# A change to a kernel

A Trainium2 kernel in raw Bass. Each change is traced through the code before it is run; then its result is given, and at the end why.

## The inputs

From the reference program:

~~~python
kernel_name = 'mk_metaformer_d2_conv_nchw256_r4_e6bd26'
~~~

The reference program's inputs, by name, type and shape:

~~~text
x: float32 [8, 64, 32, 32]
L0_conv_Wq: float32 [128, 64]
L0_conv_bq: float32 [128]
L0_conv_Wk: float32 [16, 64]
L0_conv_bk: float32 [16]
L0_conv_Wv: float32 [16, 64]
L0_conv_bv: float32 [16]
L0_conv_Wout: float32 [64, 128]
L0_conv_bout: float32 [64]
L0_ffn_Wr: float32 [64, 8]
L0_ffn_br: float32 [8]
L0_ffn_W1: float32 [8, 64, 128]
L0_ffn_b1: float32 [8, 128]
L0_ffn_W2: float32 [8, 128, 64]
L0_ffn_b2: float32 [8, 64]
L0_ffn_gamma: float32 [64]
L0_ffn_beta: float32 [64]
L1_conv_weight: float32 [64, 64, 3, 3]
L1_ffn_gate_w: float32 [64, 8]
L1_ffn_gate_b: float32 [8]
L1_ffn_W1: float32 [8, 64, 128]
L1_ffn_b1: float32 [8, 128]
L1_ffn_W2: float32 [8, 128, 64]
L1_ffn_b2: float32 [8, 64]
~~~

## The kernel

This version passes the check below. Parts that the changes do not touch are left out, as marked.

~~~python
from contextlib import ExitStack
import numpy as np
import concourse.bass as bass
from concourse import mybir
F32 = mybir.dt.float32
F32R = mybir.dt.float32r
I32 = mybir.dt.int32
ALU = mybir.AluOpType
ACT = mybir.ActivationFunctionType
X = mybir.AxisListType.X
B, C, H, W = 8, 64, 32, 32
S = H * W
P = 128
TILES = S // P
PAIRS = B // 2
HEADS, KD = 8, 16
E, F = 8, 128
UNITS = 4 * PAIRS
UT_ = 2
HALF = S // 2
# ... lines 21 to 23 left out
K_ID, K_CEN, K_IC, K_HEAD, K_REV, K_PAIR, K_HL = 0, 128, 256, 512, 520, 528, 530
# ... lines 25 to 27 left out
class Steps:
    def __init__(self, eng, sem, base):
        self.eng, self.sem, self.base, self.n = eng, sem, base, 0
    def done(self, instruction):
        instruction.then_inc(self.sem, 1)
        self.n += 1
    def wait(self):
        self.eng.wait_ge(self.sem, self.base + self.n)
def ge(eng, sem, value):
    if not isinstance(value, int) or value > 0:
        eng.wait_ge(sem, value)
# ... lines 39 to 52 left out
    vec=(
        "a_normalise+1 b_probs f_gated9-1 b_first f_gated10-1 b_second b_weights f_gated11-1 a_sum+2 f_gated12-1 "
        "f_gated13-1 a_ss0+2 f_gated14-1 f_gated15-1 a_zn+2 b_residual+1 b_centre+1 f_gated0 f_gated1 b_ss+1 "
        "a_residual+2 f_gated2 f_gated3 b_normalise+1 f_gated4 a_centre+2 f_gated5 f_gated6 a_ss1+2 b_logits+1 "
        "f_gated7 f_gated8"
    ).split(),
# ... lines 59 to 65 left out
ATTENTION_PLAN = dict(
    pool=(
        "qnorm0 rstd2_2-1 qnorm1 ulo2-1 rstd2_3-1 rstd1_0+1 ulo3-1 rstd1_1+1 rstd2_0 qnorm2 ulo0 rstd2_1 qnorm3 "
        "ulo1"
    ).split(),
    pe=(
# ... lines 72 to 78 stand in the diff
        "sum_squares2_1 query_sum3 key_max+1 normalise2_1 query_max1+1 query_sum0+1 key_norm+1 sum_squares2_2 "
        "query_sum1+1 pick_context+1 normalise2_2 block_diagonal+1 set_layer0+1 set_layer1-1 set_conv "
        "sum_squares2_3 sum_squares1_0+2 query_max2+1 normalise2_3 sum_squares1_1+2 normalise1_0+2 set_bq+2 "
        "query_sum2+1"
    ).split(),
    act=(
# ... lines 85 to 91 stand in the diff
def parts_of(plan):
    for token in plan:
        name = token.rstrip("0123456789").rstrip("+-") if "+" in token or "-" in token else token
# ... lines 95 to 99 left out
def periods(eng, plan, parts):
    def image_exists(name, b, ahead):
        return 0 <= b + ahead < B
    assert sorted(parts) == sorted(name for name, _ in parts_of(plan))
    for b in range(-MOST_AHEAD, MOST_AHEAD):
        period(b, b % 2, plan, parts, image_exists)
    with eng.Fori(0, (B - 2 * MOST_AHEAD) // 2) as i:
        for par in range(2):
            period(eng.snap(2 * i + (MOST_AHEAD + par)), par, plan, parts, lambda name, b, ahead: True)
    for b in range(B - MOST_AHEAD, B + MOST_AHEAD):
        period(b, b % 2, plan, parts, image_exists)
def pair_periods(name, parts):
    parts, plan = dict(parts), ATTENTION_PLAN[name]
    assert sorted(parts) == sorted(name for name, _ in parts_of(plan))
    for p in range(-MOST_AHEAD, PAIRS + MOST_AHEAD):
        period(p, p % 2, plan, parts,
               lambda name, p, ahead: p + ahead == 0 or 0 < p + ahead < PAIRS and not name.startswith("set_"))
def largest(vec, steps, p, n, vals, rev, m, eq, rank, q, onehot):
    wide = [p, n, E]
    steps.wait()
    steps.done(vec.tensor_reduce(m, vals, X, ALU.max))
    steps.wait()
    if n == 1:
        steps.done(vec.scalar_tensor_tensor(rank, vals, m, rev.unsqueeze(1), ALU.is_equal, ALU.mult))
    else:
        steps.done(vec.tensor_tensor(eq, vals, m.unsqueeze(2).broadcast_to(wide), ALU.is_equal))
        steps.wait()
        steps.done(vec.tensor_tensor(rank, eq, rev.unsqueeze(1).broadcast_to(wide), ALU.mult))
    steps.wait()
    steps.done(vec.tensor_reduce(q, rank, X, ALU.max))
    steps.wait()
    steps.done(vec.tensor_tensor(onehot, rank, q.unsqueeze(2).broadcast_to(wide), ALU.is_equal))
def without(vec, steps, rest, first, probs):
    steps.wait()
    steps.done(vec.scalar_tensor_tensor(rest, first, -2.0, probs, ALU.mult, ALU.add))
def build(nc, x, consts, wqb, bq2, wkv, bkv, wout, bout2, wr, br, w1a, b1a, w2ta, b2ta, gammab, betab,
          wconv, wcs, gw, gbb, w1b, b1b, w2b, b2b, selb, out):
    ctx = ExitStack()
    with ctx:
        def sb(name, shape, dt=F32):
            return ctx.enter_context(nc.sbuf_tensor(name, shape, dt))
# ... lines 141 to 144 left out
        K = sb("K", [P, K_N])
        ident = K[:, K_ID:K_ID + P]
        cen = K[:, K_CEN:K_CEN + P]
        ic = K[:, K_IC:K_IC + 256]
# ... lines 149 to 154 left out
        ones = sb("ones", [E, P])
# ... lines 156 to 168 left out
        W1A = sb("W1A", [P, E, 2, F], F32R)
        B1A = sb("B1A", [F, E])
        HB = sb("HB", [F, 2, HALF])
# ... lines 172 to 178 stand in the diff
        WC = sb("WC", [P, 3, 5, C], F32R)
        WCS = W1stage[:, 0:5, :].rearrange("p a n -> p (a n)")[:, 0:C * TAPS]
        CSCALE = sb("CSCALE", [P, 1])
# ... lines 182 to 193 left out
        XC = sb("XC", [P, PAIRS, S])
        T = sb("T", [P, B, TILES, C])
        U = sb("U", [P, B, TILES, C])
        UTR = sb("UTR", [P, B, S], F32R)
        XR = T[:, :, :, :].rearrange("p (q i) t c -> p q (i t c)", i=2)
        usum = sb("usum", [P, B, 4])
# ... lines 200 to 205 left out
        KV = sb("KV", [C, S])
# ... lines 207 to 215 left out
        QS = sb("QS", [P, 2, 512])
# ... lines 217 to 219 left out
        SQ2 = sb("SQ2", [P, 2, 4, C])
# ... lines 221 to 224 left out
        pow_half = sb("pow_half", [P, 2 * TILES])
        u8 = sb("u8", [P, E])
        R = sb("R", [E, 32, E])
# ... lines 228 to 240 stand in the diff
        W2S = sb("W2S", [F, 2, C])
        HA = XC[:, 0:2, :]
        ZA, SQA, ZN, ZG = (tiles(XN[:, k // 2, (k % 2) * HALF:(k % 2 + 1) * HALF]) for k in range(4))
# ... lines 244 to 252 left out
        CV = sb("CV", [P, HALF])
# ... lines 254 to 269 left out
        ZC = QS[:, 1, :]
        OUT = W1stage[0:C, :, :].rearrange("p a n -> p (a n)")
        ps = ctx.enter_context(nc.psum_tensor("ps", [P, 8, HALF], F32))
        s = {name: sem(name) for name in (
            "ld_const", "ld_x0", "ld_x", "ld_att", "ld_ffn0", "ld_conv", "ld_ffn1", "ld_w1b", "ld_sel", "memsets", "set_dve", "set_w2",
            "set_woc", "set_bo", "set_wocev", "set_w2ev", "set_b2ev",
            "x", "centred", "sq1", "ss1", "var1", "rstd1", "xn_tok", "xnT", "xn", "kv_ps", "kv", "kmax", "kexp",
# ... lines 277 to 283 stand in the diff
            "b_elo", "b_eT", "b_et", "b_gate", "b_lg", "b_exp", "b_top", "b_cw", "b_cwT", "b_cwt",
            "f_h", "f_gelu", "f_cw", "f_hg", "f_start", "f_w2", "f_out", "f_stored",
        )}
        block = ctx.enter_context(nc.Block())
# ... lines 288 to 293 stand in the diff
            return ap.bitcast(F32)
        SET_BQ, SET_BO, SET_W1A, SET_SIGNS, SET_CONV, SET_W1B, SET_F1 = 3, 5, 7, 9, 11, 13, 20
        LD_ATT, LD_FFN0, LD_FFN1 = 6 * 16, 8 * 16, 5 * 16
        @block.sync
        def _(sp):
# ... lines 299 to 305 left out
            for dst, src in ((WR[:, :], wr), (BR[:, :], br), (W1stage[:, :, :], w1a), (B1A[:, :], b1a),
                             (W2TA[:, :, :], w2ta), (B2TA[:, :], b2ta), (GAMMA[:, :], gammab), (BETA[:, :], betab)):
                sp.dma_start(dst, src).then_inc(s["ld_ffn0"], 16)
# ... lines 309 to 316 left out
            with sp.Fori(0, B) as b:
                sp.wait_ge(s["f_out"], b + 1)
                sp.dma_start(out[bass.ds(b, 1), :, :].rearrange("a c n -> c (a n)"), OUT).then_inc(s["f_stored"], 16)
            sp.wait_ge(s["f_stored"], 16 * B)
        @block.gpsimd
        def _(pool):
            for tile, value in ((pow_half[:, :], -0.5), (ones[:, :], 1.0), (f32(ones_r[:, :]), 1.0),
# ... lines 324 to 329 left out
                def part(p, par):
                    cols = slice(h * TILES, (h + 1) * TILES)
                    rstd(var1[:, cols], rstd1_[:, cols], TILES, 2 * p + h + 1, "var1", "rstd1")
                return part
            def qnorm(g):
                def part(p, par):
                    n = 4 * p + g
                    pool.wait_ge(s["rqsum"], n + 1)
                    q = QS[:, n % 2, :].rearrange("p (g d) -> p g d", d=KD)
                    pool.tensor_tensor(q, q, rqsum[:, n % 2, :].unsqueeze(2).broadcast_to([P, 32, KD]), ALU.mult)\
                        .then_inc(s["qnorm"], 1)
                return part
            def rstd2_(g):
                def part(p, par):
                    n = 4 * p + g
                    rstd(var2[:, n % 2, :], rstd2[:, n % 2, :], 4, n + 1, "var2", "rstd2")
                return part
            def ulo(g):
                def part(p, par):
                    n, k = 4 * p + g, g % 2
                    pool.wait_ge(s["uhi"], n + 1)
                    hi = f32(US[:, k, :, 0, :]).rearrange("p (j b) c -> p b j c", b=2)
                    lo = US[:, k, :, 1, :].rearrange("p (j b) c -> p b j c", b=2)
                    for i in range(2):
                        ins = pool.tensor_tensor(lo[:, i], U[:, 2 * p + i, UT_ * g:UT_ * g + UT_, :], hi[:, i],
                                                 ALU.subtract)
                    ins.then_inc(s["ulo"], 1)
                return part
            pool.wait_ge(s["memsets"], 1)
            pair_periods("pool", [(f"rstd1_{h}", rstd1(h)) for h in range(2)]
                         + [(f"{name}{g}", part(g)) for g in range(4)
# ... lines 361 to 374 stand in the diff
                rstd(varB[:, :], rstdB[:, :], TILES, b + 1, "b_var", "b_rstd")
            periods(pool, PLAN["pool"], dict(
                [("a_rstd0", a_rstd(0)), ("a_rstd1", a_rstd(1)), ("b_rstd", b_rstd)]))
        @block.tensor
        def _(pe):
            mm = pe.matmul
            def centre(h):
                def part(p, par):
# ... lines 383 to 387 left out
                    for t in range(4 * h, 4 * h + 4):
                        ins = mm(SA[:, t * P:(t + 1) * P], XC[:, p, t * P:(t + 1) * P], cen, start=True, stop=True)
                    ins.then_inc(s["centred"], 1)
                return part
            def xn_to_channels(h):
                def part(p, par):
                    pe.wait_ge(s["xn_tok"], 2 * p + h + 1)
                    for t in range(4 * h, 4 * h + 4):
                        ins = pe.transpose(SA[:, t * P:(t + 1) * P], XNT[:, t, :], ident)
                    ins.then_inc(s["xnT"], 1)
                return part
            def keys_values(h):
                def part(p, par):
                    pe.wait_ge(s["xn"], 2 * p + h + 1)
                    if p == 0:
                        pe.wait_ge(s["ld_att"], LD_ATT)
                    mm(ps[0:C, h, :], WKV[:, :], XN[:, p % 2, h * HALF:(h + 1) * HALF], start=True, stop=True)\
                        .then_inc(s["kv_ps"], 1)
                return part
            def kv_to_tokens(p, par):
                pe.wait_ge(s["kexp"], p + 1)
                for t in range(TILES):
                    ins = pe.transpose(SA[:, t * C:(t + 1) * C], KV[:, t * P:(t + 1) * P], ident[0:C, 0:C])
                ins.then_inc(s["kvT_ps"], 1)
            def context(p, par):
                pe.wait_ge(s["kvT"], p + 1)
                for t in range(TILES):
                    ins = mm(ps[0:32, 1, 0:32], KVT[:, t, 0:32], KVT[:, t, 32:64], start=(t == 0), stop=(t == TILES - 1))
                ins.then_inc(s["ctx"], 1)
            def context_turned(p, par):
# ... lines 418 to 420 left out
            def context_out(p, par):
# ... lines 422 to 428 left out
            def queries(g):
                def part(p, par):
# ... lines 431 to 437 left out
                    if n >= 2:
                        pe.wait_ge(s["qsub"], n - 1)
# ... lines 440 to 447 left out
                def part(p, par):
                    n = 4 * p + g
                    pe.wait_ge(s["qnorm"], n + 1)
                    if n >= 1:
                        pe.wait_ge(s["qT"], n)
                    for r in range(4):
                        ins = pe.transpose(ps[:, QT_BANK, r * P:(r + 1) * P], QS[:, n % 2, r * P:(r + 1) * P], ident)
                    ins.then_inc(s["qT_ps"], 1)
                return part
            def residual(g):
                def part(p, par):
# ... lines 459 to 465 left out
                    mm(a, ones_r[:, :], BOR, start=True, stop=False, skip_group_check=True)
                    for j in range(UT_):
                        t = UT_ * g + j
                        ins = mm(a[:, j * 256:(j + 1) * 256], XC[:, p, t * P:(t + 1) * P], ic, start=False, stop=False,
# ... lines 470 to 472 left out
            def attend(g):
                def part(p, par):
# ... lines 475 to 478 left out
                    for r in range(4):
                        ins = mm(a[:, r * P:(r + 1) * P], QT[:, n % 2, r, :], M[:, p % 2, r % 2, :],
# ... lines 481 to 483 left out
            def u_to_channels(g):
                def part(p, par):
# ... lines 486 to 489 left out
                    for r in range(4):
                        ins = pe.transpose(ps[:, UT_BANK, r * P:(r + 1) * P].bitcast(F32R),
# ... lines 492 to 494 left out
            def set_outputs(p, par):
                pe.wait_ge(s["ld_const"], 16)
# ... lines 497 to 503 stand in the diff
                            ("context_out", context_out)]
# ... lines 505 to 517 stand in the diff
            rp.done(mm(r_ps[0:E, 0:E], u8[:, :], WR[:, :], start=True, stop=True))
            pe.wait_ge(s["router_dve"], RD_P1)
            rp.done(mm(r_ps[0:E, 0:E], ones[:, 0:E], R[:, 1, :], start=True, stop=True))
            pe.wait_ge(s["router_dve"], RD_D2)
            rp.done(mm(ps[:, UT_BANK, 0:4 * B], ones[:, :], D2[:, :, :].rearrange("p b k -> p (b k)"),
                       start=True, stop=True))
            pe.wait_ge(s["router_dve"], RD_WD)
# ... lines 525 to 551 stand in the diff
            def a_z_turned(b, par):
                pe.wait_ge(s["a_zc"], b + 1)
                for j in range(4):
                    ins = pe.transpose(ps[:, A_BANK, j * P:(j + 1) * P], ZC[:, j * P:(j + 1) * P], ident)
                ins.then_inc(s["a_zT"], 1)
            def a_vT(h):
                def part(b, par):
                    pe.wait_ge(s["a_vlo"], b + 1)
                    ge(pe, s["a_img"], 2 * b + h)
                    for j in range(4):
                        ins = pe.transpose(ps[:, V_BANK, j * P:(j + 1) * P].bitcast(F32R),
                                           VS[:, 4 * h + j].rearrange("p k c -> p (k c)"), ident_r[:, :])
                    ins.then_inc(s["a_vT"], 1)
                return part
            def b_conv(k):
                def part(b, par):
                    if k == 0:
                        pe.wait_ge(s["a_img"], 2 * b + 2)
                        ge(pe, s["b_cwt"], 2 * b)
                    for r in range(2 * k, 2 * k + 2):
                        for dx in range(3):
                            ins = mm(ps[:, B_BANK, :],
# ... lines 574 to 579 left out
            def b_to_tokens(b, par):
                pe.wait_ge(s["b_cv"], b + 1)
                for j in range(4):
                    ins = pe.transpose(ps[:, B_BANK, j * P:(j + 1) * P], CV[:, j * P:(j + 1) * P], ident)
                ins.then_inc(s["b_cvT"], 1)
            def b_to_channels(h):
                def part(b, par):
                    pe.wait_ge(s["b_elo"], b + 1)
                    if h == 1:
                        pe.wait_ge(s["b_et"], 2 * b + 1)
                    for j in range(4):
                        ins = pe.transpose(ps[:, B_BANK, j * P:(j + 1) * P].bitcast(F32R),
                                           ES[:, 2 * j + h].rearrange("p k c -> p (k c)"), ident_r[:, :])
                    ins.then_inc(s["b_eT"], 1)
# ... lines 594 to 601 left out
                def part(b, par):
                    pe.wait_ge(s["b_cw"], 2 * (b + 1))
                    if h == 1:
                        pe.wait_ge(s["b_cwt"], 2 * b + 1)
                    for j in range(4):
                        ins = pe.transpose(ps[0:32, B_BANK, j * P:(j + 1) * P].bitcast(F32R),
                                           CWS[:, 4 * h + j].rearrange("p k e -> p (k e)"), ident_r[:, :])
                    ins.then_inc(s["b_cwT"], 1)
# ... lines 610 to 613 left out
                def part(b, par):
                    if m == 0:
                        pe.wait_ge(s["b_cwt"], 2 * (b + 1))
                    ge(pe, s["f_gelu"], 16 * b + m - 1)
                    for w in range(2):
                        ins = mm(ps[:, H_BANK[m % 2], :], W1B[:, e, w, :], ET[:, par, c * HALF:(c + 1) * HALF],
                                 start=(w == 0), stop=(w == 1))
                    ins.then_inc(s["f_h"], 1)
# ... lines 622 to 624 left out
                def part(b, par):
                    ge(pe, s["f_hg"], 16 * b + m - 1)
                    mm(ps[:, CW_BANK[m % 2], :], SEL[:, e, :], CWT[:, par, c * HALF:(c + 1) * HALF],
                       start=True, stop=True).then_inc(s["f_cw"], 1)
# ... lines 629 to 639 left out
                def part(b, par):
                    pe.wait_ge(s["f_hg"], 16 * b + 2 * e + 2)
                    for c in range(2):
                        ins = mm(acc[c * C:(c + 1) * C, :], W2B[:, e, :], HG[:, (2 * e + c) % 4, :],
                                 start=False, stop=(e == E - 1), skip_group_check=True)
                    ins.then_inc(s["f_w2"], 1)
# ... lines 646 to 659 left out
        def _(vec):
            vr = vec.tensor_reduce
            tt = vec.tensor_tensor
            st = steps_of(vec, s["set_dve"])
            def split(hi, lo, whole):
                st.done(vec.tensor_copy(hi, whole))
                st.wait()
                st.done(tt(lo, whole, f32(hi), ALU.subtract))
            def bias_rows(rows, src):
# ... lines 669 to 671 left out
                st.wait()
# ... lines 673 to 683 left out
            def set_layer0(p, par):
                vec.wait_ge(s["ld_ffn0"], LD_FFN0)
                split(W1A[:, :, 0, :], W1A[:, :, 1, :], W1stage[:, :, :])
                assert st.n == SET_W1A
            def set_conv(p, par):
                vec.wait_ge(s["ld_conv"], 16)
                st.done(vec.tensor_scalar(WCstage, WCstage, 0.0, 2.0, ALU.is_gt, ALU.mult))
                st.wait()
# ... lines 692 to 697 left out
                st.wait()
                st.done(vec.tensor_scalar(CSCALE[:, :], CSCALE[:, :], 1.0 / (C * TAPS), None, ALU.mult))
                assert st.n == SET_CONV
            def set_layer1(p, par):
# ... lines 702 to 707 left out
                st.wait()
                vec.wait_ge(s["memsets"], 5)
                st.done(vec.tensor_scalar(B2lo[:, :], B2lo[:, :], hlmask[:, 1:2], None, ALU.mult))
                st.wait()
# ... lines 712 to 716 left out
            def variance(ss, var, eps, k, ss_sem, var_sem):
                vec.wait_ge(s[ss_sem], k)
                vec.tensor_scalar(var, ss, 1.0 / C, eps, ALU.mult, ALU.add).then_inc(s[var_sem], 1)
            def order_rows(h):
                def part(p, par):
                    vec.wait_ge(s["ld_x0" if p == 0 else "ld_x"], 16)
                    vec.tensor_copy(XC[:, p, h * HALF:(h + 1) * HALF].rearrange("p (y x) -> p y x", x=W),
                                    XR[:, p, :].rearrange("p (y h x) -> p h y x", h=2, x=W)[:, h])\
                        .then_inc(s["x"], 1)
                return part
            def sum_squares1(h):
                def part(p, par):
                    vec.wait_ge(s["sq1"], 2 * p + h + 1)
                    cols = slice(h * TILES, (h + 1) * TILES)
                    vr(ss1[:, cols], SQ1[:, 4 * h:4 * h + 4, :].rearrange("p t (b c) -> p (t b) c", b=2), X, ALU.add)\
                        .then_inc(s["ss1"], 1)
                    variance(ss1[:, cols], var1[:, cols], LN_C_EPS, 2 * p + h + 1, "ss1", "var1")
                return part
            def normalise1(h):
                def part(p, par):
                    vec.wait_ge(s["rstd1"], 2 * p + h + 1)
                    tt(XNT[:, 4 * h:4 * h + 4, :].rearrange("p t (b c) -> p (t b) c", b=2), tiles(ps[:, h, :]),
                       rstd1_[:, h * TILES:(h + 1) * TILES].unsqueeze(2).broadcast_to([P, TILES, C]), ALU.mult)\
                        .then_inc(s["xn_tok"], 1)
                return part
            def key_max(p, par):
                vec.wait_ge(s["kv"], 2 * p + 2)
                vr(nkmax[:, :], KV[0:32, :], X, ALU.max, negate=True).then_inc(s["kmax"], 1)
            def key_norm(p, par):
# ... lines 746 to 748 left out
                vec.tensor_scalar(r01[:, :], pairmask, rksum[:, 0:1], None, ALU.mult).then_inc(s["rk"], 1)
            def pick_context(p, par):
# ... lines 751 to 753 left out
                vec.tensor_scalar(Z[:, :, :], own[0], r01[:, 0:1], None, ALU.mult).then_inc(s["z"], 1)
# ... lines 755 to 763 left out
            def query_max(g):
                def part(p, par):
# ... lines 766 to 773 left out
                    tt(QS[:, n % 2, :].rearrange("p (g d) -> p g d", d=KD), q,
                       qmax[:, :].unsqueeze(2).broadcast_to([P, 32, KD]), ALU.subtract).then_inc(s["qsub"], 1)
                return part
            def query_sum(g):
                def part(p, par):
                    n = 4 * p + g
                    vec.wait_ge(s["qexp"], n + 1)
                    ge(vec, s["rqsum"], n)
                    vr(qsum[:, :], QS[:, n % 2, :].rearrange("p (g d) -> p g d", d=KD), X, ALU.add)\
                        .then_inc(s["qsum"], 1)
                    vec.wait_ge(s["qsum"], n + 1)
                    vec.reciprocal(rqsum[:, n % 2, :], qsum[:, :]).then_inc(s["rqsum"], 1)
                return part
            def sum_squares2(g):
                def part(p, par):
                    n = 4 * p + g
                    vec.wait_ge(s["sq2"], n + 1)
                    vr(ss2[:, n % 2, :], SQ2[:, n % 2], X, ALU.add).then_inc(s["ss2"], 1)
                    variance(ss2[:, n % 2, :], var2[:, n % 2, :], LN_T_EPS, n + 1, "ss2", "var2")
                return part
            def normalise2(g):
                def part(p, par):
# ... lines 796 to 807 left out
                    vec.tensor_copy(US[:, k, :, 0, :].rearrange("p (j b) c -> p b j c", b=2),
                                    U[:, 2 * p:2 * p + 2, UT_ * g:UT_ * g + UT_, :]).then_inc(s["uhi"], 1)
# ... lines 810 to 820 left out
            vec.wait_ge(s["uT"], UNITS)
            rd.done(vr(u8[:, :], usum[:, :, :], X, ALU.add))
            assert rd.n == RD_U8
            vec.wait_ge(s["router_pe"], 1)
            rd.done(vec.scalar_tensor_tensor(R[:, 0, :], ps[0:E, QT_BANK, 0:E], 1.0 / S, BR[:, :], ALU.mult, ALU.add))
            def softmax(src, dst, m, a_step):
                rd.wait()
                rd.done(vr(RV[:, m], R[:, src, :], X, ALU.max, negate=True))
                vec.wait_ge(s["router_act"], a_step)
                rd.done(vec.reciprocal(RV[:, m + 2], RV[:, m + 1]))
                rd.wait()
# ... lines 832 to 834 left out
            vec.wait_ge(s["router_pe"], 2)
            rd.done(vec.tensor_scalar(R[:, 3, :], ps[0:E, QT_BANK, 0:E], float(S), CAPACITY, ALU.mult, ALU.max))
            rd.done(vec.tensor_scalar(R[:, 5, :], ps[0:E, QT_BANK, 0:E], float(S), CAPACITY, ALU.mult, ALU.is_gt))
            rd.wait()
            rd.done(vec.reciprocal(R[:, 4, :], R[:, 3, :]))
            rd.wait()
            rd.done(vec.tensor_scalar(R[:, 4, :], R[:, 4, :], CAPACITY, -1.0, ALU.mult, ALU.add))
            rd.wait()
            rd.done(tt(R[:, 4, :], R[:, 4, :], R[:, 5, :], ALU.mult))
            rd.wait()
            rd.done(vec.scalar_tensor_tensor(R[:, 6, :], R[:, 4, :], 1.0, R[:, 1, :], ALU.add, ALU.mult))
# ... lines 846 to 851 left out
            rd.wait()
            rd.done(tt(RV[:, 10], RV[:, 6], RV[:, 7], ALU.subtract))
            assert rd.n == RD_DIFF, rd.n
            vec.wait_ge(s["router_act"], 3)
            rd.done(vec.tensor_scalar(RV[:, 9], RV[:, 8], 1.0, None, ALU.add))
            rd.wait()
            rd.done(vec.reciprocal(vals[:, 0:1], RV[:, 9]))
            rd.wait()
            rd.done(tt(vals[:, 1:2], RV[:, 8], vals[:, 0:1], ALU.mult))
            rd.done(vec.tensor_scalar(vals[:, 2:4], Rq[:, :, 0], -1.0, float(E), ALU.mult, ALU.add))
            rd.wait()
            rd.done(tt(D2[:, :, :], vals[:, :].unsqueeze(1).broadcast_to([E, B, 4]),
                       ident[0:E, 0:B].unsqueeze(2).broadcast_to([E, B, 4]), ALU.mult))
            assert rd.n == RD_D2, rd.n
            rd.done(vec.tensor_scalar(R[:, 11, :], R[:, 8, :], vals[:, 0:1], None, ALU.mult))
            rd.wait()
            rd.done(vec.scalar_tensor_tensor(R[:, 12, :], R[:, 10, :], vals[:, 1:2], R[:, 11, :], ALU.mult, ALU.add))
            assert rd.n == RD_WD, rd.n
            vec.wait_ge(s["router_pe"], 3)
            rd.done(vec.tensor_copy(WI[:, :, :].rearrange("p b k -> p (b k)"), ps[:, UT_BANK, 0:4 * B]))
            rd.wait()
            rd.done(vec.tensor_copy(IDX[:, :].rearrange("p (b k) -> p b k", k=2), WI[0:1, :, 2:4]))
            assert rd.n == RD_IDX, rd.n
            vec.wait_ge(s["router_pe"], 4)
# ... lines 876 to 888 stand in the diff
            def paired(bank):
                return bank.rearrange("p (j h c) -> p j h c", h=2, c=C)
            def by_pairs(tile):
                return tile.rearrange("p (h j) c -> p j h c", h=2)
            def split_tokens(whole, parts, b, hi, lo, read):
                ge(vec, s[read], 2 * b)
                vec.tensor_copy(parts[:, :, 0, :], whole[:, :, :]).then_inc(s[hi], 1)
                vec.wait_ge(s[hi], b + 1)
# ... lines 897 to 903 stand in the diff
                    vec.wait_ge(s["a_sq"], 2 * b + k + 1)
                    vr(ssA[:, :], SQA[:, :, :], X, ALU.add).then_inc(s["a_ss"], 1)
                    variance(ssA[:, :], varA[:, :], (LN_T_EPS, LN_C_EPS)[k], 2 * b + k + 1, "a_ss", "a_var")
                return part
            def a_zn(b, par):
                vec.wait_ge(s["a_rstd"], 2 * b + 1)
                tt(ZN[:, :, :], ZA[:, :, :], bcast(rstdA[:, :]), ALU.mult).then_inc(s["a_zn"], 1)
                vec.wait_ge(s["a_zn"], b + 1)
                tt(ZG, ZN, GAMMA[:, :].unsqueeze(1).broadcast_to([P, TILES, C]), ALU.mult).then_inc(s["a_zg"], 1)
            def a_residual(b, par):
                vec.wait_ge(s["a_zg"], b + 1)
                vec.wait_ge(s["t_beta"], b + 1)
                tt(TA[:, :, :], image(T, b), ZG[:, :, :], ALU.add).then_inc(s["a_t"], 1)
            def a_centre(b, par):
                vec.wait_ge(s["a_t"], b + 1)
                vr(sumA[:, :], TA[:, :, :], X, ALU.add).then_inc(s["a_sum"], 1)
                vec.wait_ge(s["a_sum"], b + 1)
                vec.scalar_tensor_tensor(XA[:, :, :], bcast(sumA[:, :]), -1.0 / C, TA[:, :, :], ALU.mult, ALU.add)\
                    .then_inc(s["a_xc"], 1)
            def a_normalise(b, par):
                vec.wait_ge(s["a_rstd"], 2 * b + 2)
                tt(V[:, :, :], XA[:, :, :], bcast(rstdA[:, :]), ALU.mult).then_inc(s["a_v"], 1)
                vec.wait_ge(s["a_v"], b + 1)
                split_tokens(V, VS, b, "a_vhi", "a_vlo", "a_vT")
            def b_residual(b, par):
                vec.wait_ge(s["b_cvT"], b + 1)
                tt(TF[:, par], by_pairs(TA[:, :, :]), paired(ps[:, B_BANK, :]), ALU.add).then_inc(s["b_t"], 1)
            def b_centre(b, par):
                vec.wait_ge(s["b_t"], b + 1)
                vr(sumB[:, :], TF[:, par].rearrange("p j h c -> p (j h) c"), X, ALU.add).then_inc(s["b_sum"], 1)
                vec.wait_ge(s["b_sum"], b + 1)
                vec.scalar_tensor_tensor(XB[:, :, :], bcast(sumB[:, :]), -1.0 / C,
                                         TF[:, par].rearrange("p j h c -> p (j h) c"), ALU.mult, ALU.add)\
                    .then_inc(s["b_xc"], 1)
            def b_sum_squares(b, par):
                vec.wait_ge(s["b_sq"], b + 1)
                vr(ssB[:, :], SQB[:, :, :], X, ALU.add).then_inc(s["b_ss"], 1)
                variance(ssB[:, :], varB[:, :], LN_T_EPS, b + 1, "b_ss", "b_var")
            def b_normalise(b, par):
                vec.wait_ge(s["b_rstd"], b + 1)
                tt(EN[:, :, :], XB[:, :, :], bcast(rstdB[:, :]), ALU.mult).then_inc(s["b_en"], 1)
                vec.wait_ge(s["b_en"], b + 1)
                split_tokens(EN, ES, b, "b_ehi", "b_elo", "b_eT")
            def b_logits(b, par):
# ... lines 948 to 951 left out
                steps.wait()
                steps.done(tt(G[:, 0], G[:, 0], parts[:, 1], ALU.add))
                steps.wait()
                steps.done(vr(gv[:, 0, :], G[:, 0], X, ALU.max))
                steps.wait()
                steps.done(tt(G[:, 1], G[:, 0], gv[:, 0, :].unsqueeze(2).broadcast_to([P, TILES, E]), ALU.subtract))
            def b_probs(b, par):
# ... lines 959 to 961 left out
                steps.wait()
                steps.done(vec.reciprocal(gv[:, 2, :], gv[:, 1, :]))
                steps.wait()
# ... lines 965 to 972 left out
            def b_weights(b, par):
                steps = steps_of(vec, s["b_top"], 16 * b + 14)
                steps.wait()
                steps.done(tt(G[:, 8], G[:, 5], G[:, 7], ALU.add))
                steps.wait()
                steps.done(tt(G[:, 9], G[:, 8], G[:, 2], ALU.mult))
                steps.wait()
# ... lines 980 to 983 left out
                tt(CWS[:, :, 1::2, :], cw, f32(CWS[:, :, 0::2, :]), ALU.subtract).then_inc(s["b_cw"], 1)
            def f_gated(m):
                def part(b, par):
                    vec.wait_ge(s["f_gelu"], 16 * b + m + 1)
                    vec.wait_ge(s["f_cw"], 16 * b + m + 1)
                    ge(vec, s["f_w2"], 8 * b + m // 2 - 1)
                    tt(HG[:, m % 4, :], HB[:, m % 2, :], ps[:, CW_BANK[m % 2], :], ALU.mult).then_inc(s["f_hg"], 1)
# ... lines 991 to 999 left out
        def _(act):
            av = act.activation
            def square1(h):
                def part(p, par):
                    act.wait_ge(s["centred"], 2 * p + h + 1)
                    av(SQ1[:, 4 * h:4 * h + 4, :].rearrange("p t c -> p (t c)"), ps[:, h, :], ACT.Square)\
                        .then_inc(s["sq1"], 1)
                return part
            def channels1(h):
                def part(p, par):
                    act.wait_ge(s["xnT"], 2 * p + h + 1)
                    if p >= 2:
                        act.wait_ge(s["q_ps"], 4 * (p - 2) + 2 * h + 2)
                    av(XN[:, p % 2, h * HALF:(h + 1) * HALF], ps[:, h, :], ACT.Copy).then_inc(s["xn"], 1)
                return part
            def keys_values(h):
                def part(p, par):
                    act.wait_ge(s["kv_ps"], 2 * p + h + 1)
                    if p >= 1:
                        act.wait_ge(s["kvT_ps"], p)
                    av(KV[:, h * HALF:(h + 1) * HALF], ps[0:C, h, :], ACT.Identity, bias=BKV[:, 0:1])\
                        .then_inc(s["kv"], 1)
# ... lines 1022 to 1026 left out
            def tokens_kv(p, par):
                act.wait_ge(s["kvT_ps"], p + 1)
                av(KVT[:, :, :].rearrange("p t c -> p (t c)"), SA[:, 0:TILES * C], ACT.Copy).then_inc(s["kvT"], 1)
            def outputs(p, par):
# ... lines 1031 to 1033 left out
                av(M[:, p % 2].rearrange("p i n -> p (i n)"), ps[:, 1, 0:2 * P], ACT.Copy).then_inc(s["m"], 1)
            def query_exp(g):
                def part(p, par):
                    n = 4 * p + g
                    act.wait_ge(s["qsub"], n + 1)
                    av(QS[:, n % 2, :], QS[:, n % 2, :], ACT.Exp).then_inc(s["qexp"], 1)
                return part
            def query_channels(g):
                def part(p, par):
                    n = 4 * p + g
                    act.wait_ge(s["qT_ps"], n + 1)
                    if n >= 2:
                        act.wait_ge(s["att"], n - 1)
                    av(QT[:, n % 2].rearrange("p r n -> p (r n)"), ps[:, QT_BANK, :], ACT.Copy).then_inc(s["qT"], 1)
                return part
            def residual(g):
                def part(p, par):
# ... lines 1051 to 1055 left out
                    av(SQ2[:, k], ps[:, AT_BANK[k], :].rearrange("p (r x c) -> p r x c", x=2, c=C)[:, :, 1, :],
                       ACT.Square).then_inc(s["sq2"], 1)
                    for i in range(2):
                        ins = av(T[:, 2 * p + i, UT_ * g:UT_ * g + UT_, :], a[:, :, i, 0, :], ACT.Copy)
                    ins.then_inc(s["t_res"], 1)
                return part
            def u_channels(g):
                def part(p, par):
                    n = 4 * p + g
                    act.wait_ge(s["uT_ps"], n + 1)
                    src = ps[:, UT_BANK, :].rearrange("p (j b n) -> p j b n", j=UT_, b=2)
                    for i in range(2):
                        ins = av(UTR[:, 2 * p + i, UT_ * g * P:UT_ * (g + 1) * P].rearrange("p (j n) -> p j n", n=P),
                                 src[:, :, i, :], ACT.Copy, accum_out=usum[:, 2 * p + i, g:g + 1])
                    ins.then_inc(s["uT"], 1)
                return part
# ... lines 1072 to 1086 stand in the diff
            av(R[:, 7, :], R[:, 6, :], ACT.Exp, bias=RV[:, 3], accum_out=RV[:, 4]).then_inc(s["router_act"], 1)
            act.wait_ge(s["router_dve"], RD_DIFF)
            av(RV[:, 8], RV[:, 10], ACT.Exp, scale=-1.0).then_inc(s["router_act"], 1)
            av(gelu_table[:, :], R[:, 1, 0:1], ACT.Gelu)
            def a_select(b, par):
                ge(act, s["a_z_ps"], b)
# ... lines 1093 to 1113 stand in the diff
                    av(SQA[:, :, :], (ZA, XA)[k][:, :, :], ACT.Square).then_inc(s["a_sq"], 1)
                return part
            def a_image(h):
                def part(b, par):
                    act.wait_ge(s["a_vT"], 2 * b + h + 1)
                    if h == 0:
                        ge(act, s["b_conv"], b - 1)
                    av(VP[:, par, h + 1:h + H:2, 1:W + 1],
                       ps[:, V_BANK, :].rearrange("p (y x) -> p y x", x=W), ACT.Copy).then_inc(s["a_img"], 1)
                return part
            def b_scale(b, par):
                act.wait_ge(s["b_conv"], b + 1)
                av(CV[:, :], ps[:, B_BANK, :], ACT.Copy, scale=CSCALE[:, 0:1]).then_inc(s["b_cv"], 1)
            def b_square(b, par):
                act.wait_ge(s["b_xc"], b + 1)
                av(SQB[:, :, :], XB[:, :, :], ACT.Square).then_inc(s["b_sq"], 1)
            def b_channels(h):
                def part(b, par):
                    act.wait_ge(s["b_eT"], 2 * b + h + 1)
                    av(ET[:, par, h * HALF:(h + 1) * HALF], ps[:, B_BANK, :], ACT.Copy).then_inc(s["b_et"], 1)
                return part
            def b_exp(b, par):
                act.wait_ge(s["b_lg"], 4 * b + 4)
                av(G[:, 1], G[:, 1], ACT.Exp).then_inc(s["b_exp"], 1)
            def b_gates_out(h):
                def part(b, par):
                    act.wait_ge(s["b_cwT"], 2 * b + h + 1)
                    av(CWT[:, par, h * HALF:(h + 1) * HALF], ps[0:32, B_BANK, :], ACT.Copy)\
                        .then_inc(s["b_cwt"], 1)
                return part
            def f_gelu(m):
                def part(b, par):
                    act.wait_ge(s["f_h"], 16 * b + m + 1)
                    ge(act, s["f_hg"], 16 * b + m - 1)
                    av(HB[:, m % 2, :], ps[:, H_BANK[m % 2], :], ACT.Gelu, bias=B1B[:, m // 2:m // 2 + 1])\
                        .then_inc(s["f_gelu"], 1)
                return part
            def f_result(b, par):
                act.wait_ge(s["f_w2"], 8 * b + 8)
                ge(act, s["f_stored"], 16 * b)
                for h in range(2):
                    ins = av(OUT.rearrange("p (y h x) -> p h y x", h=2, x=W)[:, h],
                             ps[h * C:(h + 1) * C, ACC_BANK, :].rearrange("p (y x) -> p y x", x=W), ACT.Copy)
                ins.then_inc(s["f_out"], 1)
            act.wait_ge(s["set_w2ev"], 1)
            act.wait_ge(s["router_dve"], RD_IDX)
            periods(act, PLAN["act"], dict(
                [(f"f_gelu{m}", f_gelu(m)) for m in range(SLOTS)]
                    + [("f_result", f_result), ("a_z_copy", a_z_copy)]
                    + [("a_select", a_select)]
                    + [(f"a_hidden{n}", a_gelu(n)) for n in range(4)]
# ... lines 1165 to 1170 left out
RD_MAX2 = 12
RD_DIFF = RD_MAX2 + 2 + 4 + 1 + 4 + 1
RD_D2 = RD_DIFF + 5
# ... lines 1174 to 1181 stand in the diff
    c = eye - np.float32(1.0 / C)
    k[:, K_ID:K_ID + P] = np.eye(P)
    for i in range(2):
# ... lines 1185 to 1197 left out
def kernel(**inputs):
# ... lines 1199 to 1220 left out
    arrays = dict(
        x=a["x"].reshape(B, C, S), consts=k, wqb=wqb, bq2=bq2, wkv=wkv, bkv=bkv, wout=a["L0_conv_Wout"],
# ... lines 1223 to 1239 left out
~~~

## The check

Each version is built for the chip and then run in the instruction-level simulator with its race detector on. The run must end, and the outputs must be finite and agree with the reference within bounds. A version can fail by a data race, a semaphore race, a deadlock, NaN or inf, wrong values, a read of memory that it has not written, or a refusal by the build. The simulator fills memory that was never written with NaN and refuses most reads of bytes that still belong to an earlier tile.

## Change 1, to the kernel above

~~~diff
--- before.py
+++ after.py
@@ -72,7 +72,7 @@
         "set_outputs+1 residual0 attend0 q_to_channels1 residual1 u_to_channels2-1 xn_to_channels0+1 attend1 "
         "queries0+1 xn_to_channels1+1 u_to_channels3-1 keys_values0+1 q_to_channels2 keys_values1+1 residual2 "
         "attend2 queries1+1 u_to_channels0 q_to_channels3 residual3 kv_to_tokens+1 queries2+1 context+1 "
-        "queries3+1 context_turned+1 attend3 centre0+2 context_out+1 u_to_channels1 q_to_channels0+1 centre1+2"
+        "queries3+1 context_turned+1 set_second-3 attend3 centre0+2 context_out+1 u_to_channels1 q_to_channels0+1 centre1+2"
     ).split(),
     vec=(
         "sum_squares2_0 normalise1_1+1 query_max3 order_rows0+2 normalise2_0 set_bo+1 order_rows1+2 query_max0+1 "
@@ -85,7 +85,7 @@
         "channels1_1+1 query_channels2 keys_values0+1 keys_values1+1 u_channels3-1 residual2 query_exp0+1 "
         "key_exp+1 query_channels3 query_exp1+1 tokens_kv+1 set_outputs+1 square1_0+2 u_channels0 residual3 "
         "outputs+1 u_channels1 query_channels0+1 square1_1+2 query_exp2+1 residual0+1 query_channels1+1 "
-        "channels1_0+2 u_channels2 residual1+1 query_exp3+1"
+        "channels1_0+2 u_channels2 residual1+1 set_second-3 query_exp3+1"
     ).split(),
 )
 MOST_AHEAD = 2
@@ -172,7 +172,7 @@
         W2TA = HB[0:C, :, :].rearrange("p a (e f) -> p (a e) f", f=F)
         W2A = sb("W2A", [F, E, C])
         B2TA = sb("B2TA", [C, E])
-        B2A = sb("B2A", [E, C])
+        B2A = sb("B2A", [E, 2, C])
         GAMMA = sb("GAMMA", [P, C])
         BETA = sb("BETA", [P, C])
         WCstage = W1stage[:, 0:5, :].rearrange("p a n -> p (a n)")[:, 0:TAPS * C].rearrange("p (t c) -> p t c", c=C)
@@ -228,13 +228,11 @@
         RV = sb("RV", [E, 16, 1])
         Rq = sb("Rq", [E, 2, 1])
         vals = sb("vals", [E, 4])
-        D1 = KV[0:E, 0:B * C].rearrange("p (b c) -> p b c", c=C)
         D2 = sb("D2", [E, B, 4])
         wdT = sb("wdT", [E, E])
-        b2row = sb("b2row", [E, C])
+        B2C = sb("B2C", [P, B])
         WI = sb("WI", [P, B, 4])
         IDX = sb("IDX", [1, B * 2], I32)
-        B2A_b = SQ2[:, :, :, :].rearrange("p k r c -> p (k r) c")
         gelu_table = sb("gelu_table", [E, 1])
         W1S = sb("W1S", [P, 2, 2, F], F32R)
         B1S = sb("B1S", [F, 2])
@@ -277,7 +275,7 @@
             "rk", "kvT_ps", "kvT", "ctx", "z", "ctxT", "bd", "m_ps", "m",
             "q_ps", "qmax", "qsub", "qexp", "qsum", "rqsum", "qnorm", "qT_ps", "qT", "at_open", "att", "t_res", "sq2",
             "ss2", "var2", "rstd2", "u", "uhi", "ulo", "uT_ps", "uT",
-            "router_dve", "router_pe", "router_act", "u_biased", "t_beta",
+            "router_dve", "router_pe", "router_act", "t_beta",
             "a_sel", "a_h", "a_gelu", "a_z_ps", "a_zc", "a_zT", "a_z", "a_sq", "a_ss", "a_var", "a_rstd", "a_zn", "a_zg", "a_t",
             "a_sum", "a_xc", "a_v", "a_vhi", "a_vlo", "a_vT", "a_img",
             "b_conv", "b_cv", "b_cvT", "b_t", "b_sum", "b_xc", "b_sq", "b_ss", "b_var", "b_rstd", "b_en", "b_ehi",
@@ -288,6 +286,10 @@
         SA = ps[:, 0:2, :].rearrange("p a n -> p (a n)")
         Q_BANK, QT_BANK, AT_BANK, UT_BANK = (2, 3), 4, (5, 6), 7
         A_BANK, B_BANK, V_BANK, H_BANK, CW_BANK, ACC_BANK = 0, 1, 2, (3, 4), (5, 6), 7
+        def early(b):
+            return isinstance(b, int) and b < MOST_AHEAD
+        def a_bank(n, b):
+            return (H_BANK + CW_BANK)[n] if early(b) else A_BANK
         def image(tile, b):
             return tile[:, bass.ds(b, 1), :, :].rearrange("p a t c -> p (a t) c")
         def f32(ap):
@@ -361,14 +363,10 @@
                             for name, part in (("qnorm", qnorm), ("rstd2_", rstd2_), ("ulo", ulo))])
             pool.wait_ge(s["ld_ffn0"], LD_FFN0)
             pool.wait_ge(s["t_res"], UNITS)
+            pool.wait_ge(s["router_dve"], RD_IDX)
             with pool.Fori(0, B) as b:
                 pool.tensor_tensor(image(T, b), image(T, b), BETA[:, :].unsqueeze(1).broadcast_to([P, TILES, C]),
                                    ALU.add).then_inc(s["t_beta"], 1)
-            pool.wait_ge(s["router_dve"], RD_B2)
-            with pool.Fori(0, B) as b:
-                pool.tensor_tensor(image(U, b), image(U, b),
-                                   B2A_b[:, bass.ds(b, 1), :].broadcast_to([P, TILES, C]),
-                                   ALU.add).then_inc(s["u_biased"], 1)
             def a_rstd(k):
                 return lambda b, par: rstd(varA[:, :], rstdA[:, :], TILES, 2 * b + k + 1, "a_var", "a_rstd")
             def b_rstd(b, par):
@@ -497,7 +495,14 @@
                 pe.wait_ge(s["ld_att"], LD_ATT)
                 mm(ps[:, 6, 0:P], WOUT[:, :], ic[0:C, 0:P], start=True, stop=True).then_inc(s["set_woc"], 1)
                 mm(ps[0:C, 7, 0:P], BOUT2[:, :], ic[0:C, 0:P], start=True, stop=True).then_inc(s["set_bo"], 1)
-            pair_periods("pe", [("set_outputs", set_outputs)] + [(f"{name}{h}", part(h)) for h in range(2) for name, part in (
+            def set_second(p, par):
+                pe.wait_ge(s["ld_ffn0"], LD_FFN0)
+                pe.wait_ge(s["qsub"], UNITS)
+                for e in range(E):
+                    ins = mm(ps[:, Q_BANK[0], e * C:(e + 1) * C], W2TA[:, e, :], ic[0:C, C:P], start=True, stop=True)
+                ins.then_inc(s["set_w2"], 1)
+                mm(ps[0:E, Q_BANK[1], 0:C], B2TA[:, :], ic[0:C, C:P], start=True, stop=True).then_inc(s["set_w2"], 1)
+            pair_periods("pe", [("set_second", set_second), ("set_outputs", set_outputs)] + [(f"{name}{h}", part(h)) for h in range(2) for name, part in (
                                     ("centre", centre), ("xn_to_channels", xn_to_channels),
                                     ("keys_values", keys_values))]
                          + [("kv_to_tokens", kv_to_tokens), ("context", context), ("context_turned", context_turned),
@@ -505,13 +510,7 @@
                          + [(f"{name}{g}", part(g)) for g in range(4) for name, part in (
                              ("queries", queries), ("q_to_channels", q_to_channels), ("residual", residual),
                              ("attend", attend), ("u_to_channels", u_to_channels))])
-            pe.wait_ge(s["ld_ffn0"], LD_FFN0)
             pe.wait_ge(s["qT"], UNITS)
-            pe.wait_ge(s["qsub"], UNITS)
-            for e in range(E):
-                ins = mm(ps[:, Q_BANK[0], e * C:(e + 1) * C], W2TA[:, e, :], ic[0:C, C:P], start=True, stop=True)
-            ins.then_inc(s["set_w2"], 1)
-            mm(ps[0:E, Q_BANK[1], 0:C], B2TA[:, :], ic[0:C, C:P], start=True, stop=True).then_inc(s["set_w2"], 1)
             rp = steps_of(pe, s["router_pe"])
             r_ps = ps[:, QT_BANK, :]
             pe.wait_ge(s["router_dve"], RD_U8)
@@ -525,27 +524,30 @@
             rp.done(pe.transpose(r_ps[0:E, 0:E], R[:, 12, :], ident[0:E, 0:E]))
             pe.wait_ge(s["router_dve"], RD_WDT)
             pe.wait_ge(s["set_b2ev"], 1)
-            rp.done(mm(r_ps[0:E, 0:C], wdT[:, :], B2A[:, :], start=True, stop=True))
-            pe.wait_ge(s["router_dve"], RD_D1)
-            rp.done(mm(r_ps[:, :], ones[:, :], D1[:, :, :].rearrange("p b c -> p (b c)"), start=True, stop=True))
+            rp.done(mm(r_ps[:, 0:B], B2A[:, :, :].rearrange("p h c -> p (h c)"), wdT[:, :], start=True, stop=True))
             def a_hidden(n):
                 def part(b, par):
                     k, c = n // 2, n % 2
-                    if n == 0:
-                        pe.wait_ge(s["a_sel"], 2 * (b + 1))
+                    if c == 0:
+                        pe.wait_ge(s["a_sel"], 4 * b + 2 * k + 1)
+                    if early(b):
+                        ge(pe, s["a_gelu"], 4 * (b - 1) + n + 1)
+                    elif n == 0:
                         ge(pe, s["a_z"], b)
                     else:
                         pe.wait_ge(s["a_gelu"], 4 * b + n)
                     for w in range(2):
-                        ins = mm(ps[:, A_BANK, :], W1S[:, k, w, :],
+                        ins = mm(ps[:, a_bank(n, b), :], W1S[:, k, w, :],
                                  UTR[:, bass.ds(b, 1), c * HALF:(c + 1) * HALF].rearrange("p a n -> p (a n)"),
                                  start=(w == 0), stop=(w == 1))
                     ins.then_inc(s["a_h"], 1)
                 return part
             def a_output(b, par):
-                pe.wait_ge(s["a_gelu"], 4 * b + 4)
+                ge(pe, s["a_z"], b)
                 for k in range(2):
+                    pe.wait_ge(s["a_sel"], 4 * b + 2 * k + 2)
                     for c in range(2):
+                        pe.wait_ge(s["a_gelu"], 4 * b + 2 * k + c + 1)
                         ins = mm(ps[c * C:(c + 1) * C, A_BANK, :], W2S[:, k, :], HA[:, k, c * HALF:(c + 1) * HALF],
                                  start=(k == 0), stop=(k == 1), skip_group_check=True)
                 ins.then_inc(s["a_z_ps"], 1)
@@ -876,13 +878,7 @@
             rd.done(vec.tensor_copy(wdT[:, :], ps[0:E, QT_BANK, 0:E]))
             assert rd.n == RD_WDT, rd.n
             vec.wait_ge(s["router_pe"], 5)
-            rd.done(vec.tensor_copy(b2row[:, :], ps[0:E, QT_BANK, 0:C]))
-            rd.wait()
-            rd.done(tt(D1[:, :, :], b2row[:, :].unsqueeze(1).broadcast_to([E, B, C]),
-                       ident[0:E, 0:B].unsqueeze(2).broadcast_to([E, B, C]), ALU.mult))
-            assert rd.n == RD_D1, rd.n
-            vec.wait_ge(s["router_pe"], 6)
-            rd.done(vec.tensor_copy(B2A_b[:, :, :].rearrange("p b c -> p (b c)"), ps[:, QT_BANK, :]))
+            rd.done(vec.tensor_copy(B2C[:, :], ps[:, QT_BANK, 0:B]))
             assert rd.n == RD_B2, rd.n
             def bcast(col):
                 return col.unsqueeze(2).broadcast_to([P, TILES, C])
@@ -897,7 +893,6 @@
                 tt(parts[:, :, 1, :], whole[:, :, :], f32(parts[:, :, 0, :]), ALU.subtract).then_inc(s[lo], 1)
             def a_sum(b, par):
                 vec.wait_ge(s["a_zT"], b + 1)
-                vec.wait_ge(s["u_biased"], b + 1)
                 tt(by_pairs(ZA), paired(ps[:, A_BANK, :]), by_pairs(image(U, b)), ALU.add).then_inc(s["a_z"], 1)
             def a_sum_squares(k):
                 def part(b, par):
@@ -1072,15 +1067,18 @@
             def set_outputs(p, par):
                 act.wait_ge(s["set_woc"], 1)
                 av(WOC[:, :], ps[:, 6, 0:P], ACT.Copy).then_inc(s["set_wocev"], 1)
-            pair_periods("act", [("set_outputs", set_outputs)] + [(f"{name}{h}", part(h)) for h in range(2) for name, part in (
+            def set_second(p, par):
+                act.wait_ge(s["set_w2"], 2)
+                av(W2A[:, :, :].rearrange("p e c -> p (e c)"), ps[:, Q_BANK[0], :], ACT.Copy).then_inc(s["set_w2ev"], 1)
+                for h in range(2):
+                    ins = av(B2A[:, h, :], ps[0:E, Q_BANK[1], 0:C], ACT.Copy)
+                ins.then_inc(s["set_b2ev"], 1)
+            pair_periods("act", [("set_second", set_second), ("set_outputs", set_outputs)] + [(f"{name}{h}", part(h)) for h in range(2) for name, part in (
                                      ("square1_", square1), ("channels1_", channels1), ("keys_values", keys_values))]
                          + [("key_exp", key_exp), ("tokens_kv", tokens_kv), ("outputs", outputs)]
                          + [(f"{name}{g}", part(g)) for g in range(4) for name, part in (
                              ("query_exp", query_exp), ("query_channels", query_channels), ("residual", residual),
                              ("u_channels", u_channels))])
-            act.wait_ge(s["set_w2"], 2)
-            av(W2A[:, :, :].rearrange("p e c -> p (e c)"), ps[:, Q_BANK[0], :], ACT.Copy).then_inc(s["set_w2ev"], 1)
-            av(B2A[:, :], ps[0:E, Q_BANK[1], 0:C], ACT.Copy).then_inc(s["set_b2ev"], 1)
             act.wait_ge(s["router_dve"], RD_MAX1)
             av(R[:, 1, :], R[:, 0, :], ACT.Exp, bias=RV[:, 0], accum_out=RV[:, 1]).then_inc(s["router_act"], 1)
             act.wait_ge(s["router_dve"], RD_MAX2)
@@ -1093,21 +1091,24 @@
                 for k in range(2):
                     e = act.value_load(IDX[0:1, bass.ds(2 * b + k, 1)], min_val=0, max_val=E - 1)
                     av(W1S[:, k], f32(W1A[:, bass.ds(e, 1), :, :]).rearrange("p a k f -> p (a k) f"), ACT.Copy)
-                    av(B1S[:, k:k + 1], B1A[:, bass.ds(e, 1)], ACT.Copy)
+                    av(B1S[:, k:k + 1], B1A[:, bass.ds(e, 1)], ACT.Copy).then_inc(s["a_sel"], 1)
                     av(W2S[:, k, :], W2A[:, bass.ds(e, 1), :].rearrange("p a c -> p (a c)"), ACT.Copy,
                        scale=WI[:, bass.ds(b, 1), k:k + 1].rearrange("p a k -> p (a k)")).then_inc(s["a_sel"], 1)
             def a_gelu(n):
                 def part(b, par):
                     k, c = n // 2, n % 2
                     if n == 0:
-                        act.wait_ge(s["a_sel"], 2 * (b + 1))
+                        act.wait_ge(s["a_sel"], 4 * (b + 1))
                     act.wait_ge(s["a_h"], 4 * b + n + 1)
-                    av(HA[:, k, c * HALF:(c + 1) * HALF], ps[:, A_BANK, :], ACT.Gelu, bias=B1S[:, k:k + 1])\
+                    av(HA[:, k, c * HALF:(c + 1) * HALF], ps[:, a_bank(n, b), :], ACT.Gelu, bias=B1S[:, k:k + 1])\
                         .then_inc(s["a_gelu"], 1)
                 return part
             def a_z_copy(b, par):
                 act.wait_ge(s["a_z_ps"], b + 1)
-                av(ZC, ps[:, A_BANK, :], ACT.Copy).then_inc(s["a_zc"], 1)
+                if early(b):
+                    act.wait_ge(s["router_dve"], RD_B2)
+                bias = B2C[:, bass.ds(b, 1)]
+                av(ZC, ps[:, A_BANK, :], ACT.Identity, bias=bias).then_inc(s["a_zc"], 1)
             def a_square(k):
                 def part(b, par):
                     act.wait_ge(s[("a_z", "a_xc")[k]], b + 1)
@@ -1174,8 +1175,7 @@
 RD_WD = RD_D2 + 2
 RD_IDX = RD_WD + 2
 RD_WDT = RD_IDX + 1
-RD_D1 = RD_WDT + 2
-RD_B2 = RD_D1 + 1
+RD_B2 = RD_WDT + 1
 def constants():
     k = np.zeros((P, K_N), np.float32)
     eye = np.eye(C, dtype=np.float32)
~~~

### Trace

1. Hunks, in order.
 - Plans: `set_second-3` joins the pe and act lists.
 - `B2A` grows to [E, 2, C]; `D1`, `b2row` and `B2A_b` go; `B2C` [P, 8] arrives; semaphore `u_biased` goes.
 - `early(b)` and `a_bank(n, b)`: banks 3, 4, 5, 6 for b < 2, else bank 0.
 - Pool: the U bias loop goes; the BETA loop waits for `RD_IDX`.
 - PE: `set_second` becomes a part (banks 2, 3); the router's last two matmuls become one into bank 4, columns 0:8; `a_hidden` and `a_output` get new waits.
 - DVE: one copy into `B2C`; `a_sum` loses its `u_biased` wait.
 - ACT: `set_second` part; `a_sel` counts four per image; `a_z_copy` adds `B2C` as bias.
 - Constants: `RD_B2 = RD_WDT + 1`.

2. Does `set_second-3` run exactly once? Pair periods go from -2 to 5, and the existence test gives p + ahead == 0 at p = 3 only, since later values are refused for names starting with `set_`. The name parses to `set_second`, which matches the parts list. It runs once on each engine.

3. Can it deadlock? PE waits for `ld_ffn0`, which DVE's `set_layer0+1` already needs in period -1, and for `qsub` 16. The last `queries` were issued in PE period 2 (`queries3+1`), and DVE's `query_max3` stands near the start of its period 3. ACT's copy of `set_second` comes after `residual3`, which needs PE's `attend3`; that follows PE's `set_second`, which needs nothing from those ACT parts. No cycle appears.

4. Are banks 2 and 3 free for it? `qsub` 16 covers DVE's last read of the query banks. ACT's reads raise `set_w2ev` and `set_b2ev`. The first rewrite of bank 3 is `a_hidden0` at b = 0, after the router's `pe.wait_ge(s["set_b2ev"], 1)`. Closed.

5. Is the new router matmul right? `B2A` viewed as [8, 128] is stationary and `wdT` [8, 8] moves, so the output is [128, 8], the bias per (half, channel) and image. Both halves of `B2A` are written by ACT before `set_b2ev`. It is the fifth `rp.done`, matching DVE's `router_pe` 5, and `RD_B2` is one step after `RD_WDT`. Rows h*64 + c match the rows `a_output` writes, so adding `B2C` in `a_z_copy` replaces the old bias on U, and the removed `u_biased` wait has no remaining producer to order.

6. Are the `a_sel` counts consistent? Per image they are 4b+1 (W1S, B1S for k=0), 4b+2 (W2S k=0), 4b+3 and 4b+4. `a_hidden` waits for 4b+2k+1 and `a_output` for 4b+2k+2. The Trainium skill's PSUM page says ScalarE's queue is strict FIFO, and the increment on the B1S copy follows the W1S copy. `a_select` for the next image waits for `a_z_ps` at b, so W1S, W2S and HA are not overwritten under a reader.

7. First early image, b = 0. `a_hidden0` waits for `a_sel` 1 and writes bank 3. `a_hidden1` has c = 1, so no `a_sel` wait; `ge(pe, s["a_gelu"], 4 * (b - 1) + n + 1)` has value -2, so no wait. It writes `a_bank(1, 0)` = bank 4 with `start=True`. Who still reads bank 4? DVE runs `vec.wait_ge(s["router_pe"], 5)` and then copies `ps[:, QT_BANK, 0:B]` into `B2C`, raising `RD_B2`.

8. Does any printed wait put that copy before `a_hidden1`? `a_sel` 1 comes from ACT, which waited for `RD_IDX`, two DVE steps before `RD_B2`. PE's last router wait is `RD_WDT`. The only new wait for `RD_B2` is in ACT's `a_z_copy`, which follows `a_z_ps` and so comes after all four hidden matmuls. Lines 646 to 659, just before the PE periods, are left out and could hold a wait; the printed lines show none. On those lines PE's write and DVE's read of bank 4 are unordered, and the write covers the same columns.

9. Banks 5 and 6 for n = 2, 3: ACT's `residual` reads of them precede `a_select` in ACT's queue, and DVE's uses precede the router steps PE waited for. For b = 1, the wait is `a_gelu` n+1, the read of the same bank for image 0. Both close.

10. Middle image, b = 2, where all of `a_hidden` uses bank 0. `a_hidden3` waits for `a_gelu` 4*2+3 = 11, so gelus 0 to 2 are done, and writes bank 0. Then `a_output`: `ge(pe, s["a_z"], 2)` is old, `a_sel` 10 is old, and for k = 0, c = 0 the wait is `a_gelu` 4*2+0+0+1 = 9, already met at 11. So its matmul with `start=True` writes partitions 0:64 of `A_BANK` = bank 0. ACT's `a_gelu(3)` reads all of bank 0 after `a_h` 12, and raises `a_gelu` to 12 only when that read is over.

11. Is gelu 3 ordered before that write? The removed line was `pe.wait_ge(s["a_gelu"], 4 * b + 4)` at the head of `a_output`, which demanded 12. The new code reaches 12 only before the last matmul (k = 1, c = 1). The first three need 9, 10 and 11. So the k = 0 matmuls may overwrite the hidden tile for n = 3 while ACT is reading it or before it reads it. For b < 2 the banks differ, which is what the finer waits suit; b from 2 to 7 all share bank 0. The PE plan's placement of `a_output` is left out: feed-forward parts between it and `a_hidden3` might give an indirect order through `f_hg`, but nothing printed does.

12. The skill's PSUM page says a TensorE write and a ScalarE read on one bank and quadrant at once raise a collision, and colliding reads mostly get wrong data. The simulator's race detector would report the unordered pair before values are compared.

13. `a_hidden0` for b = 2 waits for `a_z` 2, which follows DVE's read of bank 0 for image 1. That closes; the release of bank 0 between images holds.

14. Forecast: two unordered PSUM accesses stand on the printed lines: bank 4 at image 0 (`a_hidden1` against the `B2C` copy), met first, and bank 0 from image 2 on (`a_output` against `a_gelu(3)`). Either one should be reported as a data race; only an order in left-out lines could close them. No build refusal, deadlock or unwritten read was found.

Verdict before the run: it fails with a data race (chance of passing: 13 in 100).

### Result

The version failed with a data race.

~~~text
PsumBankConflict: PSUM bank conflict (core 0): PE WRITE(ps) and the earlier DVE READ(ps) both use PSUM bank 4, partitions 0-31, and nothing orders them: the earlier instruction is DVE instruction #259 and engine PE is only synchronized with DVE instructions through #258.
Prior Instruction I-2917 : DVE TensorCopy wait:S[router_pe]>=5 out=[dt.float32@B2C_set:[[8, 128], [1, 8]]] in=[dt.float32@ps_set+2048:[[4096, 128], [1, 8]]]  update:S[router_dve]++1
Current Instruction I-980 :  PE Matmult out=[dt.float32@ps_set+2048:[[4096, 128], [1, 512]]] in=[dt.float32r@UTR_set+512:[[8192, 128], [1, 512]], dt.float32r@W1S_set:[[512, 128], [1, 128]]] start_tensor_calc=True stop_tensor_calc=False tile_size=(128, 128) tile_position=(0, 0) 
~~~

## Trying a fix

Step 8 found this fault: PE's Matmult into bank 4 is `a_hidden1`, and DVE #259 is the `B2C` copy behind `router_pe` 5; PE knows DVE only through #258. The patch also mends step 11's bank 0 slip in `a_output`.

~~~diff
--- before.py
+++ after.py
@@ -532,4 +532,6 @@
                         pe.wait_ge(s["a_sel"], 4 * b + 2 * k + 1)
                     if early(b):
+                        if n == 1:
+                            pe.wait_ge(s["router_dve"], RD_B2)
                         ge(pe, s["a_gelu"], 4 * (b - 1) + n + 1)
                     elif n == 0:
@@ -545,4 +547,6 @@
             def a_output(b, par):
                 ge(pe, s["a_z"], b)
+                if not early(b):
+                    pe.wait_ge(s["a_gelu"], 4 * b + 4)
                 for k in range(2):
                     pe.wait_ge(s["a_sel"], 4 * b + 2 * k + 2)
~~~

`RD_B2` puts the `B2C` copy before `a_hidden1`, and DVE raises it without needing that matmul. From image 2, `a_gelu` 4b+4 ends every read of bank 0 before `a_output` writes; it was the old wait, so a deadlock is unlikely. The main risk lies in the unprinted PE plan: a feed-forward matmul may reuse banks 3 to 6 before image 1's gelus have read them. An `a_output` of image 1 placed earlier would order that. Chance of passing: 84 in 100.

The patched version passed the check.

The run confirms that the patched version passes; it was not run on a chip. The `RD_B2` wait cures the bank 4 fault and gives up only the overlap of `a_hidden1`, and of the PE work queued after it, with the `B2C` copy. At image 1 that wait is already met. The same wait straight after the router's last matmul would also order the pair, but would hold `a_hidden0` too. No run tested the `a_output` hunk alone, so its need is not proven. The forecast's risk about banks 3 to 6 rests on the left-out PE plan.

## Why change 1 failed

A matmul may write its quadrants of a PSUM bank only when waits, direct or through other engines, put it after the last access to them by another engine. Here that access is DVE's `B2C` copy, and no wait put `a_hidden1` after it. In the kernel before the change, hidden tiles stayed in bank 0. The next bank-4 writer on the printed lines, the matmul that raises `f_h`, comes after a wait on `b_cwt`, which depends on DVE work queued after the router's last copy out of bank 4.

The Trainium skill's PSUM page says a TensorE write and a VectorE read of one bank and quadrant at once raise a collision and can return wrong data, so on a chip `B2C` could receive wrong values if the two overlap.

The trace in hindsight. Steps 7 and 8 decided it, and both hold. Step 8 left open whether the left-out lines before the PE periods hold a wait; the message settles that, since PE is synchronized only through the DVE instruction before the copy. Steps 3 and 9 lean partly on left-out waits of ACT's `residual` and on left-out DVE reads of banks 5 and 6; the passing run shows no fault there.

The second forecast fault, `a_output` against `a_gelu(3)` in bank 0 from image 2 on, was not confirmed by a run, as the first stopped the check, and left-out lines could still order it. The patched version closes it on the printed lines: `if not early(b):` restores the wait for `4 * b + 4`, 12 at b = 2.

To carry over. When a change moves a matmul's output into other PSUM banks, find the last access by another engine to each new bank, read or write, and the wait or chain of waits that orders the matmul after it. When waits are made finer because tiles got separate banks, check the iterations that still share one.
